# A change to a kernel

A Trainium2 kernel in raw Bass. Each change is traced through the code before it is run; then its result is given, and at the end why.

## The inputs

The reference program's inputs, by name, type and shape:

~~~text
x: float32 [16, 128, 128]
ctx_1024: float32 [16, 128, 128]
L0_xattn_Wq: float32 [128, 128]
L0_xattn_bq: float32 [128]
L0_xattn_Wk: float32 [128, 128]
L0_xattn_bk: float32 [128]
L0_xattn_Wv: float32 [128, 128]
L0_xattn_bv: float32 [128]
L0_xattn_Wo: float32 [128, 128]
L0_xattn_bo: float32 [128]
L0_ffn_router_w: float32 [128, 8]
L0_ffn_router_b: float32 [8]
L0_ffn_w1: float32 [8, 128, 1024]
L0_ffn_b1: float32 [8, 1024]
L0_ffn_w2: float32 [8, 512, 128]
L0_ffn_b2: float32 [8, 128]
~~~

## The kernel

This version passes the check below. Parts that the changes do not touch are left out, as marked.

~~~python
import concourse.bass as bass
from concourse import mybir
from contextlib import ExitStack
B = 16
S = 128
D = 128
HEADS = 16
HD = D // HEADS
E = 8
F = 512
PAIRS = B // 2
TOKENS = B * S
TILES = TOKENS // S + E - 1
TOKEN_COL, EXPERT_COL = 2 * D, 2 * D + 1
WIDTH = 2 * D + 2
NO_TOKEN = 2 * TOKENS
FIRST = 4
PARTS = 3
SLOTS = 6
ROWS = SLOTS * HD
DEPTH = 64
HALF = HEADS // 2
EPS = 1e-5
def xattn_ffn(nc, x, ctx_in, columns, row_vectors, w1, b1, w2, b2, out):
    f32, bf16, f16 = mybir.dt.float32, mybir.dt.bfloat16, mybir.dt.float16
    i32, u32 = mybir.dt.int32, mybir.dt.uint32
    ALU = mybir.AluOpType
    ACT = mybir.ActivationFunctionType
    X = mybir.AxisListType.X
    qk_dram = nc.dram_tensor("qk_stacked", (PAIRS, 2, ROWS, 2, HALF, 2 * S), bf16).ap()
    tiles_dram = nc.dram_tensor("tile_rows", (TILES * S, WIDTH), f32).ap()
    with ExitStack() as stack:
        def sb(name, shape, dt=f32):
            return stack.enter_context(nc.sbuf_tensor(name, shape, dt))
        def sem(name):
            return stack.enter_context(nc.semaphore(name))
        ident = sb("ident", [128, 128])
        ident_bf = sb("ident_bf", [128, 128], bf16)
# ... lines 39 to 42 left out
        number = sb("number", [128, E])
        token_no = sb("token_no", [128, 2], i32)
        empty = sb("empty", [128, WIDTH])
        eps = sb("eps", [128, 1])
        power = sb("power", [128, B])
        columns_sb = sb("columns_sb", [128, 4 * D + E + 3])
        wq_sb, wk_sb, wv_sb, wo_sb = (columns_sb[:, k * D:(k + 1) * D] for k in range(4))
# ... lines 50 to 73 left out
        rowmax = [sb(f"rowmax{u}", [128, HEADS]) for u in range(2)]
        maxres = [sb(f"maxres{u}", [128, HEADS]) for u in range(2)]
        maxparts = [sb(f"maxparts{u}", [128, 2, 8, HALF], bf16) for u in range(2)]
        maxT = [sb(f"maxT{u}", [128, S], bf16) for u in range(2)]
# ... lines 78 to 80 left out
        rsum = sb("rsum", [128, HEADS])
        att = sb("att", [128, HEADS, HD])
        attT = sb("attT", [128, S])
        rows = sb("rows", [128, 4, WIDTH])
        stats2 = sb("stats2", [128, 6])
        mv2 = [sb(f"mv2{u}", [128, 2]) for u in range(2)]
        var2 = [sb(f"var2{u}", [128, 1]) for u in range(2)]
        rstd2 = [sb(f"rstd2{u}", [128, 1]) for u in range(2)]
        x2T = sb("x2T", [128, S])
        logits = sb("logits", [128, 2, E])
        top = sb("top", [128, 2, 8])
        topi = sb("topi", [128, 2, 8], u32)
        onehot = sb("onehot", [128, 2, E], bf16)
        seen = sb("seen", [128, E], bf16)
        filled = sb("filled", [128, E])
        current = sb("current", [128, E])
        another = sb("another", [128, E])
        origin = sb("origin", [128, E])
        handed_out = sb("handed_out", [128, 1])
        counts = sb("counts", [128, 3 * E])
        short = sb("short", [128, E])
        one_more = sb("one_more", [128, E])
        current_now = sb("current_now", [128, E])
        jump = sb("jump", [128, E])
        added = [sb(f"added{k}", [128, 4 + E]) for k in range(4)]
        grown = sb("grown", [128, E])
        in_new = sb("in_new", [128, 2, E])
        place = sb("place", [128, 2, E])
        placef = sb("placef", [128, 2])
        zero = sb("zero", [128, 2], u32)
        placei = sb("placei", [128, 2], u32)
        place_at = sb("place_at", [128, 2], u32)
        numbers = [sb(f"numbers{q}", [128, 1], u32) for q in range(4)]
        expert = [sb(f"expert{q}", [1, 1], u32) for q in range(4)]
# ... lines 115 to 123 left out
        bank = [stack.enter_context(nc.psum_tensor(f"bank{n}", [128, 512], f32)) for n in range(8)]
# ... lines 125 to 134 left out
        a_mm, max_ok, maxparts_ok, maxT_mm, maxT_ok = (
            sem(n) for n in ("a_mm", "max_ok", "maxparts_ok", "maxT_mm", "maxT_ok"))
        b_mm, probs_ok, vpad_ok, pv_mm, oT_ok, o_mm, att_ok, attT_mm, attT_ok, wo_mm = (
            sem(n) for n in ("b_mm", "probs_ok", "vpad_ok", "pv_mm", "oT_ok", "o_mm", "att_ok",
                             "attT_mm", "attT_ok", "wo_mm"))
        x2_var, x2_rstd, x2n_ok, x2T_mm, x2T_ok, lg_mm, lg_read = (
            sem(n) for n in ("x2_var", "x2_rstd", "x2n_ok", "x2T_mm", "x2T_ok", "lg_mm", "lg_read"))
        onehot_ok, rank_mm, rank_read, counts_ok, jump_ok, routed, wo_read = (
            sem(n) for n in ("onehot_ok", "rank_mm", "rank_read", "counts_ok", "jump_ok", "routed", "wo_read"))
        tiles_empty = sem("tiles_empty")
        placed = [sem("placed0"), sem("placed1")]
        loaded = [sem(f"loaded{q}") for q in range(4)]
# ... lines 147 to 151 left out
        N_IN_FFN = 3 * E + 1
        def wait(eng, s, value):
            if isinstance(value, int) and value <= 0:
                return
            eng.wait_ge(s, value)
        def run_front(eng, ahead, step, depth=1, before_last=lambda: None):
            for k in range(depth):
                ahead(k, k % 2)
            for k in range(2):
                ahead(k + depth, (k + depth) % 2)
                step(k, k % 2, 0)
            with eng.Fori(1, PAIRS // 2 - 1) as i:
                for u in range(2):
                    ahead(2 * i + u + depth, (u + depth) % 2)
                    step(2 * i + u, u, i)
            for k in range(PAIRS - 2, PAIRS):
                if k + depth < PAIRS:
                    ahead(k + depth, (k + depth) % 2)
                if k == PAIRS - 1:
                    before_last()
                step(k, k % 2, k // 2)
        def slot(slot_fn, b):
            slot_fn(b, b // 2, b % 2, b // 2 % 2, 0 <= b < B, b + 1 < B, 1 <= b <= B, 2 <= b <= B + 1,
                    b % 2 == 0 and b >= 4)
        def run_slots(eng, slot_fn):
            for b in range(4):
                slot(slot_fn, b)
            with eng.Fori(1, B // 4 - 1) as i:
                for k in range(4):
                    slot_fn(4 * i + k, 2 * i + k // 2, k % 2, k // 2, True, True, True, True, k % 2 == 0)
            for b in range(B - 4, B + 3):
                slot(slot_fn, b)
        def run_tiles(eng, step_fn):
            def peeled(j):
                step_fn(j, j // 4, j % 4, lambda k: 0 <= j + k < TILES)
            for j in range(4):
                peeled(j)
            with eng.Fori(1, (TILES - 3) // 4) as i:
                for q in range(4):
                    step_fn(4 * i + q, i, q, lambda k: True)
            for j in range(4 * ((TILES - 3) // 4), TILES + 2):
                peeled(j)
# ... lines 194 to 198 left out
            def write_parts(pair, u):
                sp.wait_ge(parts_ok, 2 * pair + 2)
                dst = qk_dram[bass.ds(pair, 1), :, :, :, :, :].rearrange(
                    "o q (r d) p i t -> (d p i) (o q r) t", r=SLOTS)
                sp.dma_start(dst, parts[u][:, :, :]).then_inc(qk_out[u], 16)
            def load_qk(pair, c):
                for h in range(2):
                    src = qk_dram[bass.ds(pair, 1), :, :, h, :, :].rearrange("o q k i t -> k (o q) (i t)")
                    dst = qk[c][64 * h:64 * h + ROWS, :, :, :].rearrange("k q i t -> k q (i t)")
                    sp.dma_start(dst, src).then_inc(qk_in, 16)
            def load_expert(e):
                sp.dma_start(w1_sb[:, bass.ds(e * (2 * F), 2 * F)],
                             w1[bass.ds(e, 1), :, :].rearrange("o p f -> (o p) f")).then_inc(in_ffn, 16)
                sp.dma_start(w2_sb[:, bass.ds(e * F, F)].rearrange("p (c d) -> p c d", d=D),
                             w2[bass.ds(e, 1), :, :].rearrange("o (c p) d -> p (o c) d", p=128)
                             ).then_inc(in_ffn, 16)
                sp.dma_start(b1_sb[:, bass.ds(e * (2 * F), 2 * F)],
                             b1[bass.ds(e, 1), :].rearrange("o f -> (o f)").partition_broadcast(128)
                             ).then_inc(in_ffn, 16)
# ... lines 218 to 232 left out
            def slot_fn(b, p, u, c, now, nxt, prev, prev2, route):
                if now and u == 0 and not (isinstance(p, int) and p in (0, PAIRS - 1)):
                    sp.wait_ge(qk_in, 32 * (p + 1))
                    wait(sp, b_mm, 4 * b)
                    load_qk(p + 1, 1 - c)
                if now and u == 1:
                    load_expert(p)
                if isinstance(b, int) and b == B - 1:
                    sp.dma_start(b2_sb[:, :], b2.partition_broadcast(128)).then_inc(in_ffn, 16)
            run_slots(sp, slot_fn)
            def load_tile(j, q):
                sp.dma_start(got[q][:, :], tiles_dram[bass.ds(j * S, S), :]).then_inc(loaded[q], 16)
# ... lines 245 to 248 left out
            def step_fn(j, i, q, has):
                if has(3):
                    wait(sp, gotT_mm, j)
                    wait(sp, base_ok, j)
                    load_tile(j + 3, (q + 3) % 4)
            run_tiles(sp, step_fn)
        @block.gpsimd
        def _(pool):
# ... lines 257 to 291 left out
            for h in range(2):
                for a in range(PARTS):
# ... lines 294 to 297 left out
                    pool.drain()
            g.tensor_copy(ident_bf[:, :], ident[:, :]).then_inc(consts, 1)
            with pool.Fori(0, PAIRS // 2) as i:
                for u in range(2):
                    pair = 2 * i + u
                    pool.wait_ge(high_ok, pair + 1)
                    g.tensor_tensor(resid[u][:, :, :], qkf[u][:, :, :], parts[u][:, 0::SLOTS, :],
                                    ALU.subtract).then_inc(resid_ok, 1)
            pool.wait_ge(obias_ready, 1)
            pool.wait_ge(v_ok, PAIRS)
            def hand_out(p):
                pool.wait_ge(counts_ok, p - 1)
                g.tensor_tensor(short[:, :], counts[:, 2 * E:3 * E], filled[:, :], ALU.subtract)
                g.tensor_copy(current_now[:, :], current[:, :])
                pool.drain()
                g.tensor_scalar(one_more[:, :], short[:, :], 0.0, float(S), ALU.is_gt, ALU.mult)
                g.tensor_scalar(another[:, :], short[:, :], float(S), float(S), ALU.is_gt, ALU.mult)
                pool.drain()
                g.tensor_tensor(added[0][:, 4:], one_more[:, :], another[:, :], ALU.add)
                g.tensor_scalar(grown[:, :], short[:, :], 0.0, None, ALU.is_gt)
                pool.drain()
                g.tensor_tensor(added[1][:, 4:], added[0][:, 4:], added[0][:, 3:3 + E], ALU.add)
                g.tensor_tensor(filled[:, :], filled[:, :], added[0][:, 4:], ALU.add)
                pool.drain()
                g.tensor_tensor(added[2][:, 4:], added[1][:, 4:], added[1][:, 2:2 + E], ALU.add)
                g.tensor_tensor(origin[:, :], filled[:, :], current[:, :], ALU.add)
                pool.drain()
                g.tensor_tensor(added[3][:, 4:], added[2][:, 4:], added[2][:, 0:E], ALU.add)
                g.tensor_scalar(origin[:, :], origin[:, :], handed_out[:, 0:1], None, ALU.subtract)
                pool.drain()
                g.tensor_tensor(jump[:, :], added[3][:, 4:], origin[:, :], ALU.subtract).then_inc(jump_ok, 1)
                g.tensor_tensor(handed_out[:, :], handed_out[:, :], added[3][:, 3 + E:4 + E], ALU.add)
                pool.drain()
                g.tensor_tensor(grown[:, :], grown[:, :], jump[:, :], ALU.mult)
                pool.drain()
                g.tensor_tensor(current[:, :], current[:, :], grown[:, :], ALU.add)
            def scatter_rows(q, c):
                pool.wait_ge(routed, q + 1)
                g.tensor_tensor(place_at[:, :], placei[:, :], zero[:, :], ALU.add)
                pool.drain()
                for k in range(2):
                    g.indirect_dma_start(tiles_dram[:, :], bass.IndirectOffsetOnAxis(place_at[:, k:k + 1], 0),
                                         rows[:, 2 * c + k, :], None).then_inc(placed[k], 16)
            def slot_fn(b, p, u, c, now, nxt, prev, prev2, route):
                if nxt:
# ... lines 343 to 346 left out
                if now:
                    xb = xb_all[:, bass.ds(b, 1), :].rearrange("t o d -> t (o d)")
                    g.tensor_tensor(xb, xb, obias[:, :], ALU.add).then_inc(xb_ready, 1)
                if route:
                    hand_out(p)
                if prev:
                    w = 1 - u
                    row = rows[:, 2 * c if u else 2 * (1 - c) + 1, :]
                    pool.wait_ge(x2_var, b)
                    g.tensor_tensor(var2[w][:, :], mv2[w][:, 1:2], eps[:, :], ALU.add)
                    pool.drain()
                    g.tensor_tensor(rstd2[w][:, :], var2[w][:, :], power[:, 0:1], ALU.pow)
                    pool.drain()
                    g.tensor_scalar(row[:, D:2 * D], row[:, 0:D], mv2[w][:, 0:1], rstd2[w][:, 0:1],
                                    ALU.subtract, ALU.mult).then_inc(x2n_ok, 1)
                if route:
                    scatter_rows(p - 2, c)
            slot(slot_fn, -1)
# ... lines 365 to 367 left out
            def note_expert(j, i, q, used):
                pool.wait_ge(loaded[q], 16 * (i + 1))
                wait(pool, y_mm, used)
                g.tensor_tensor(expert[q][:, :], got[q][0:1, EXPERT_COL:WIDTH].bitcast(u32), zero[0:1, 0:1],
                                ALU.add).then_inc(expert_ok, 1)
            note_expert(0, 0, 0, 0)
            def step_fn(j, i, q, has):
                if has(1):
                    note_expert(j + 1, i + (q + 1) // 4, (q + 1) % 4, j - 2)
                if has(0):
# ... lines 378 to 384 left out
                    g.tensor_tensor(base[q][:, :], got[q][:, 0:D], b2_sb[:, bass.ds(e * D, D)],
                                    ALU.add).then_inc(base_ok, 1)
                elif has(-2):
                    pool.wait_ge(final_ok, j - 1)
# ... lines 389 to 397 left out
        def _(act):
# ... lines 399 to 403 left out
            def evac_T(pair, u):
                act.wait_ge(T_mm, pair + 1)
                wait(act, V_mm, pair - 1)
                a.copy(stagedT[u][:, :], bank[u][:, :]).then_inc(T_ok, 1)
            def evac_P(pair, u, half):
                act.wait_ge(P_mm, pair + 1)
                wait(act, resid_ok, pair - 1)
                a.activation(qkf[u][:, 0, :], bank[2 + u][:, 0:2 * S], ACT.Identity, bias=bq_sb[:, 0:1])
                a.activation(qkf[u][:, 1, :], bank[2 + u][:, 2 * S:4 * S], ACT.Identity,
                             bias=bk_sb[:, 0:1]).then_inc(qkf_ok, 1)
                act.wait_ge(qkf_ok, pair + 1)
                wait(act, qk_out[u], 16 * half)
                a.copy(parts[u][:, 0::SLOTS, :], qkf[u][:, :, :]).then_inc(high_ok, 1)
                act.wait_ge(V_mm, pair + 1)
                a.copy(v_all[:, bass.ds(2 * pair, 2), :].rearrange("k b d -> k (b d)"),
                       bank[4 + u][:, 0:2 * D]).then_inc(v_ok, 1)
            def slot_fn(b, p, u, c, now, nxt, prev, prev2, route):
                def exps(f):
                    act.wait_ge(b_mm, 4 * b + f + 1)
                    wait(act, pv_mm, 4 * b + f - 3)
                    a.activation(probsT[f][:, :], bank[2 + f % 2][:, :], ACT.Exp,
                                 scale=float(HD) ** -0.5).then_inc(probs_ok, 1)
# ... lines 426 to 428 left out
                if prev2:
                    act.wait_ge(x2T_mm, b - 1)
                    wait(act, lg_mm, b - 2)
                    a.copy(x2T[:, :], bank[7][:, 0:S]).then_inc(x2T_ok, 1)
                if prev:
                    act.wait_ge(attT_mm, b)
                    wait(act, wo_mm, b - 1)
                    a.copy(attT[:, :], bank[6][:, 0:S]).then_inc(attT_ok, 1)
                if nxt:
                    act.wait_ge(maxT_mm, b + 2)
                    a.copy(maxT[1 - u][:, :], bank[6][:, 0:S // 2].bitcast(bf16)).then_inc(maxT_ok, 1)
                if now:
                    act.wait_ge(pv_mm, 4 * b + 4)
                    wait(act, o_mm, b)
                    a.copy(oT[:, :], bank[4][:, :]).then_inc(oT_ok, 1)
            run_front(act, evac_T, evac_P, before_last=lambda: slot(slot_fn, -1))
            run_slots(act, slot_fn)
            def step_fn(j, i, q, has):
                u = q % 2
                if has(1):
                    act.wait_ge(gotT_mm, j + 2)
                    wait(act, h_mm, j)
                    a.copy(gotT[1 - u][:, :], bank[6][:, 0:S]).then_inc(gotT_ok, 1)
                if has(0):
                    act.wait_ge(gate_ok, j + 1)
                    wait(act, hid_ok, j - 1)
                    a.activation(sig[u][:, :], gate[u][:, :], ACT.Sigmoid).then_inc(sig_ok, 1)
                if has(-1):
                    act.wait_ge(hidT_mm, j)
                    wait(act, y_mm, j - 2)
                    a.copy(hidT[1 - u][:, :], bank[5 - u][:, :]).then_inc(hidT_ok, 1)
            act.wait_ge(gotT_mm, 1)
            a.copy(gotT[0][:, :], bank[6][:, 0:S]).then_inc(gotT_ok, 1)
            run_tiles(act, step_fn)
        @block.vector
        def _(dve):
# ... lines 465 to 474 left out
            dve.wait_ge(in_w, 32)
            v.tensor_scalar(bv_cols[:, :], ones[:, :], bv_sb[:, 0:1], None, ALU.mult).then_inc(bv_ready, 1)
            dve.wait_ge(in_ctx, 16)
            dve.wait_ge(x_rstd, 1)
            def stage(pair, u):
                wait(dve, T_mm, pair - 1)
                if isinstance(pair, int) and 2 * pair == FIRST:
                    dve.wait_ge(x_rstd, 2)
                for k in range(2):
                    b = bass.ds(2 * pair + k, 1)
                    v.tensor_scalar(staged[u][:, k, :], x_all[:, b, :].rearrange("t o d -> t (o d)"),
                                    mv1[:, b, 0:1].rearrange("t o d -> t (o d)"), rstd1[:, b],
                                    ALU.subtract, ALU.mult)
                v.tensor_copy(staged[u][:, 2:4, :], ctx_all[:, bass.ds(2 * pair, 2), :]).then_inc(staged_ok, 1)
            def split(pair, u, half):
                s = parts[u]
                dve.wait_ge(high_ok, pair + 1)
                dve.wait_ge(resid_ok, pair + 1)
                v.tensor_copy(s[:, 1::SLOTS, :], resid[u][:, :, :])
                v.tensor_copy(s[:, 3:5, :], s[:, 0:1, :].to_broadcast([128, 2, 2 * S]))
                v.tensor_copy(s[:, 8:12:3, :], s[:, 6:7, :].to_broadcast([128, 2, 2 * S]))
                dve.drain()
                v.tensor_tensor(s[:, 2:11:8, :], resid[u][:, :, :], s[:, 1::SLOTS, :], ALU.subtract
                                ).then_inc(parts_ok, 1)
                v.tensor_copy(s[:, 5:10:4, :], s[:, 1::SLOTS, :]).then_inc(parts_ok, 1)
            def slot_fn(b, p, u, c, now, nxt, prev, prev2, route):
                w = 1 - u
                def maxes(f):
                    dve.wait_ge(a_mm, 4 * b + f + 5)
                    v.tensor_reduce(rowmax[w][:, 4 * f:4 * f + 4],
                                    bank[f % 2][:, :].rearrange("t (j k) -> t j k", j=4), X, ALU.max
                                    ).then_inc(max_ok, 1)
                def take_ranks():
                    dve.wait_ge(rank_mm, p - 1)
                    v.tensor_copy(counts[:, :], bank[6][:, 0:3 * E]).then_inc(rank_read, 1)
                    dve.drain()
                    v.tensor_tensor(in_new[:, :, :], counts[:, 0:2 * E].rearrange("t (k e) -> t k e", k=2),
                                    filled[:, :].unsqueeze(1).to_broadcast([128, 2, E]), ALU.is_ge
                                    ).then_inc(counts_ok, 1)
                if nxt:
                    for f in range(4):
                        maxes(f)
                        if f == 1 and route:
                            take_ranks()
                if route and not nxt:
                    take_ranks()
                mp = maxparts[w]
                top_in = rowmax[w][:, :].rearrange("t (p i) -> t p i", p=2)
                res = maxres[w][:, :].rearrange("t (p i) -> t p i", p=2)
                o = bank[5][:, :].rearrange("t (h c) -> t h c", c=32)
                dve.drain()
                if nxt:
                    v.tensor_copy(mp[:, :, 0, :], top_in)
                if prev:
                    dve.wait_ge(o_mm, b)
                    v.reciprocal(rsum[:, :], o[:, :, HD])
                dve.drain()
                if nxt:
                    v.tensor_tensor(res, top_in, mp[:, :, 0, :], ALU.subtract)
                if prev:
                    wait(dve, attT_mm, b - 1)
                    v.tensor_tensor(att[:, :, :], o[:, :, 0:HD],
                                    rsum[:, :].unsqueeze(2).to_broadcast([128, HEADS, HD]),
                                    ALU.mult).then_inc(att_ok, 1)
                if nxt:
                    dve.drain()
                    v.tensor_copy(mp[:, :, 1, :], res)
                    dve.drain()
                    v.tensor_tensor(mp[:, :, 2, :], res, mp[:, :, 1, :], ALU.subtract).then_inc(maxparts_ok, 1)
                if prev:
                    if u == 1:
                        wait(dve, placed[0], 16 * (p - 1))
                        wait(dve, placed[1], 16 * (p - 1))
                    last_row = rows[:, 2 * c if u else 2 * (1 - c) + 1, :]
                    dve.wait_ge(wo_mm, b)
                    dve.wait_ge(xb_ready, b)
                    v.tensor_tensor(last_row[:, 0:D], bank[7][:, 0:D],
                                    xb_all[:, bass.ds(b - 1, 1), :].rearrange("t o d -> t (o d)"), ALU.add
                                    ).then_inc(wo_read, 1)
                    dve.drain()
                    v.bn_stats(stats2[:, :], last_row[:, 0:D])
                    dve.drain()
                    v.bn_aggr(mv2[w][:, :], stats2[:, :]).then_inc(x2_var, 1)
                if prev2:
                    dve.wait_ge(lg_mm, b - 1)
                    v.tensor_tensor(logits[:, u, :], bank[5][:, 0:E], rb_sb[:, :], ALU.add).then_inc(lg_read, 1)
                    if u == 1:
                        dve.drain()
                        for k in range(2):
                            v.max(top[:, k, :], logits[:, k, :])
                        dve.drain()
                        for k in range(2):
                            v.max_index(topi[:, k, :], top[:, k, :], logits[:, k, :])
                        dve.drain()
                        v.tensor_tensor(onehot[:, :, :], number[:, :].unsqueeze(1).to_broadcast([128, 2, E]),
                                        topi[:, :, 0:1].to_broadcast([128, 2, E]), ALU.is_equal
                                        ).then_inc(onehot_ok, 1)
                if route:
                    ranks = counts[:, 0:2 * E].rearrange("t (k e) -> t k e", k=2)
                    over_pair = lambda a: a[:, :].unsqueeze(1).to_broadcast([128, 2, E])
                    meta = rows[:, 2 * c:2 * c + 2, :]
                    v.tensor_tensor(seen[:, :], seen[:, :], onehot[:, 0, :], ALU.add)
                    v.tensor_copy(meta[:, :, TOKEN_COL:EXPERT_COL].bitcast(u32), token_no[:, :].unsqueeze(2))
                    v.tensor_copy(meta[:, :, EXPERT_COL:WIDTH].bitcast(u32), topi[:, :, 0:1])
                    dve.wait_ge(jump_ok, p - 1)
                    v.tensor_tensor(place[:, :, :], ranks, over_pair(current_now), ALU.add)
                    dve.drain()
                    v.tensor_tensor(in_new[:, :, :], in_new[:, :, :], over_pair(jump), ALU.mult)
                    v.tensor_tensor(seen[:, :], seen[:, :], onehot[:, 1, :], ALU.add)
                    v.tensor_scalar(token_no[:, :], token_no[:, :], 2 * S, None, ALU.add)
                    dve.drain()
                    v.tensor_tensor(place[:, :, :], place[:, :, :], in_new[:, :, :], ALU.add)
                    dve.drain()
                    v.tensor_tensor(place[:, :, :], place[:, :, :], onehot[:, :, :], ALU.mult)
                    dve.drain()
                    v.tensor_reduce(placef[:, :], place[:, :, :], X, ALU.add)
                    dve.drain()
                    v.tensor_copy(placei[:, :], placef[:, :]).then_inc(routed, 1)
            run_front(dve, stage, split, depth=2, before_last=lambda: slot(slot_fn, -1))
            dve.wait_ge(obias_mm, 1)
            v.tensor_tensor(obias[:, :], bank[6][:, 0:D], bo_sb[:, :], ALU.add).then_inc(obias_ready, 1)
            run_slots(dve, slot_fn)
            dve.wait_ge(in_ffn, 16 * N_IN_FFN)
            dve.wait_ge(expert_ok, 1)
            def step_fn(j, i, q, has):
                u = q % 2
                if has(0):
                    e = dve.value_load(expert[q][0:1, 0:1].bitcast(i32), min_val=0, max_val=E - 1)
                    dve.wait_ge(h_mm, j + 1)
                    v.tensor_tensor(gate[u][:, :], bank[1 + 2 * u][:, :],
                                    b1_sb[:, bass.ds(e * (2 * F) + F, F)], ALU.add).then_inc(gate_ok, 1)
                    v.tensor_tensor(up[u][:, :], bank[2 * u][:, :],
                                    b1_sb[:, bass.ds(e * (2 * F), F)], ALU.add).then_inc(up_ok, 1)
                if has(-2):
                    k = (q - 2) % 4
                    dve.wait_ge(y_mm, j - 1)
                    dve.wait_ge(base_ok, j - 1)
                    v.tensor_tensor(final[k][:, :], bank[7][:, 0:D], base[k][:, :], ALU.add).then_inc(final_ok, 1)
                if has(0):
                    if has(1):
# ... lines 615 to 617 left out
                    wait(dve, hidT_mm, j - 1)
                    v.tensor_tensor(hid[u][:, :], up[u][:, :], sig[u][:, :], ALU.mult).then_inc(hid_ok, 1)
            run_tiles(dve, step_fn)
        @block.tensor
        def _(pe):
# ... lines 623 to 625 left out
            def transposes(pair, u):
                pe.wait_ge(staged_ok, pair + 1)
                wait(pe, T_ok, pair - 1)
                for k in range(4):
                    last = t.transpose(bank[u][:, k * S:(k + 1) * S], staged[u][:, k, :], ident[:, :])
                last.then_inc(T_mm, 1)
            def project(pair, u, half):
                pe.wait_ge(T_ok, pair + 1)
                wait(pe, qkf_ok, pair - 1)
                t.matmul(bank[2 + u][:, 0:2 * S], wq_sb[:, :], stagedT[u][:, 0:2 * S], start=True, stop=True)
                t.matmul(bank[2 + u][:, 2 * S:4 * S], wk_sb[:, :], stagedT[u][:, 2 * S:4 * S],
                         start=True, stop=True).then_inc(P_mm, 1)
                wait(pe, v_ok, pair - 1)
                for k in range(2):
                    last = t.matmul(bank[4 + u][:, k * D:(k + 1) * D], stagedT[u][:, (2 + k) * S:(3 + k) * S],
                                    wv_sb[:, :], start=True, stop=True)
                last.then_inc(V_mm, 1)
            def slot_fn(b, p, u, c, now, nxt, prev, prev2, route):
# ... lines 644 to 646 left out
                def scores_for_max(f):
                    if f == 0 and u == 1:
                        pe.wait_ge(qk_in, 32 * (p + 2))
                    wait(pe, max_ok, 4 * b + f + 3)
                    lo = 64 * (f // 2)
                    for j in range(4):
                        i = 4 * (f % 2) + j
                        last = t.matmul(bank[f % 2][:, j * S:(j + 1) * S], next_qk[lo:lo + DEPTH, 0, i, :],
                                        next_qk[lo:lo + DEPTH, 1, i, :], start=True, stop=True)
                    last.then_inc(a_mm, 1)
                def scores_T(f):
                    if f == 0:
                        pe.wait_ge(maxT_ok, b + 1)
                    wait(pe, probs_ok, 4 * b + f - 1)
                    lo = 64 * (f // 2)
                    for j in range(4):
                        i = 4 * (f % 2) + j
                        dst = bank[2 + f % 2][:, j * S:(j + 1) * S]
                        t.matmul(dst, this_qk[lo:lo + DEPTH, 1, i, :], this_qk[lo:lo + DEPTH, 0, i, :],
                                 start=True, stop=False)
                        last = t.matmul(dst, pick[:, 4 * f + j:4 * f + j + 1].to_broadcast([128, S]), maxT[u][:, :],
                                        start=False, stop=True)
                    last.then_inc(b_mm, 1)
                def times_v(f):
                    pe.wait_ge(probs_ok, 4 * b + f + 1)
                    if f == 0:
                        pe.wait_ge(vpad_ok, b + 1)
                    for j in range(4):
                        last = t.matmul(bank[4][32 * j:32 * j + 32, f * S:(f + 1) * S], vpad[u][:, 4 * f + j, :],
                                        probsT[f][:, j * S:(j + 1) * S], start=True, stop=True)
                    last.then_inc(pv_mm, 1)
                def back_to_queries():
                    pe.wait_ge(oT_ok, b)
                    wait(pe, lg_read, b - 2)
                    for f in range(4):
                        last = t.transpose(bank[5][:, f * S:(f + 1) * S], oT[:, f * S:(f + 1) * S], ident[:, :])
                    last.then_inc(o_mm, 1)
                def ranks():
                    pe.wait_ge(onehot_ok, p - 1)
                    r = bank[6]
                    t.matmul(r[:, 0:E], below[:, :], onehot[:, 0, :], start=True, stop=False)
                    t.matmul(r[:, 0:E], ones_bf[:, :], seen[:, :], start=False, stop=True)
                    t.matmul(r[:, E:2 * E], below[:, :], onehot[:, 1, :], start=True, stop=False)
                    t.matmul(r[:, E:2 * E], ones_bf[:, :], onehot[:, 0, :], start=False, stop=False)
                    t.matmul(r[:, E:2 * E], ones_bf[:, :], seen[:, :], start=False, stop=True)
                    for k in range(2):
                        t.matmul(r[:, 2 * E:3 * E], ones_bf[:, :], onehot[:, k, :], start=(k == 0), stop=False)
                    t.matmul(r[:, 2 * E:3 * E], ones_bf[:, :], seen[:, :], start=False, stop=True
                             ).then_inc(rank_mm, 1)
                if now:
                    scores_T(0)
                if nxt:
                    scores_for_max(0)
                if route:
                    ranks()
                if now:
                    scores_T(1)
                if nxt:
# ... lines 705 to 712 left out
                    scores_for_max(3)
                if now:
                    times_v(0)
                    scores_T(3)
                    times_v(1)
                if prev2:
                    pe.wait_ge(x2n_ok, b - 1)
                    wait(pe, wo_read, b - 1)
                    t.transpose(bank[7][:, 0:S], rows[:, 2 * (1 - c) + u, D:2 * D], ident[:, :]).then_inc(x2T_mm, 1)
                if now:
                    times_v(2)
                if prev:
                    pe.wait_ge(att_ok, b)
                    if route:
                        pe.wait_ge(rank_read, p - 1)
                    t.transpose(bank[6][:, 0:S], att[:, :, :].rearrange("t h c -> t (h c)"),
                                ident[:, :]).then_inc(attT_mm, 1)
                if prev2:
                    pe.wait_ge(x2T_ok, b - 1)
                    if not prev:
                        pe.wait_ge(lg_read, b - 2)
                    t.matmul(bank[5][:, 0:E], x2T[:, :], rw_sb[:, :], start=True, stop=True).then_inc(lg_mm, 1)
                if now:
                    times_v(3)
                if prev:
                    pe.wait_ge(attT_ok, b)
                    t.matmul(bank[7][:, 0:D], attT[:, :], wo_sb[:, :], start=True, stop=True).then_inc(wo_mm, 1)
                if nxt:
                    pe.wait_ge(maxparts_ok, b + 2)
                    t.transpose(bank[6][:, 0:S // 2].bitcast(bf16), maxparts[w][:, :, :, :].rearrange(
                        "t p a i -> t (p a i)"), ident_bf[:, :]).then_inc(maxT_mm, 1)
            def first_scores():
                pe.wait_ge(T_ok, PAIRS)
                pe.wait_ge(consts, 2)
                slot(slot_fn, -1)
            run_front(pe, transposes, project, before_last=first_scores)
            pe.wait_ge(maxT_ok, 1)
            pe.wait_ge(bv_ready, 1)
            t.matmul(bank[6][:, 0:D], bv_cols[:, :], wo_sb[:, :], start=True, stop=True).then_inc(obias_mm, 1)
            pe.wait_ge(qkf_ok, PAIRS)
            pe.wait_ge(v_ok, PAIRS)
# ... lines 754 to 756 left out
            def tile_T(j, q, i):
                pe.wait_ge(loaded[q], 16 * (i + 1))
                t.transpose(bank[6][:, 0:S], got[q][:, D:2 * D], ident[:, :]).then_inc(gotT_mm, 1)
# ... lines 760 to 790 left out
def kernel(x, ctx_1024, L0_xattn_Wq, L0_xattn_bq, L0_xattn_Wk, L0_xattn_bk, L0_xattn_Wv, L0_xattn_bv,
# ... lines 792 to 809 left out
    args = [nc.dram_tensor(n, a.shape, mybir.dt.from_np(a.dtype), kind="ExternalInput").ap()
            for n, a in arrays.items()]
    out = nc.dram_tensor("out", (TOKENS, D), mybir.dt.float32, kind="ExternalOutput").ap()
# ... lines 813 to 816 left out
~~~

## The check

Each version is built for the chip and then run in the instruction-level simulator with its race detector on. The run must end, and the outputs must be finite and agree with the reference within bounds. A version can fail by a data race, a semaphore race, a deadlock, NaN or inf, wrong values, a read of memory that it has not written, or a refusal by the build. The simulator fills memory that was never written with NaN and refuses most reads of bytes that still belong to an earlier tile.

## Change 1, to the kernel above

~~~diff
--- before.py
+++ after.py
@@ -100,15 +100,12 @@
         counts = sb("counts", [128, 3 * E])
         short = sb("short", [128, E])
         one_more = sb("one_more", [128, E])
-        current_now = sb("current_now", [128, E])
         jump = sb("jump", [128, E])
         added = [sb(f"added{k}", [128, 4 + E]) for k in range(4)]
         grown = sb("grown", [128, E])
         in_new = sb("in_new", [128, 2, E])
         place = sb("place", [128, 2, E])
-        placef = sb("placef", [128, 2])
         zero = sb("zero", [128, 2], u32)
-        placei = sb("placei", [128, 2], u32)
         place_at = sb("place_at", [128, 2], u32)
         numbers = [sb(f"numbers{q}", [128, 1], u32) for q in range(4)]
         expert = [sb(f"expert{q}", [1, 1], u32) for q in range(4)]
@@ -139,8 +136,8 @@
                              "attT_mm", "attT_ok", "wo_mm"))
         x2_var, x2_rstd, x2n_ok, x2T_mm, x2T_ok, lg_mm, lg_read = (
             sem(n) for n in ("x2_var", "x2_rstd", "x2n_ok", "x2T_mm", "x2T_ok", "lg_mm", "lg_read"))
-        onehot_ok, rank_mm, rank_read, counts_ok, jump_ok, routed, wo_read = (
-            sem(n) for n in ("onehot_ok", "rank_mm", "rank_read", "counts_ok", "jump_ok", "routed", "wo_read"))
+        onehot_ok, rank_mm, rank_read, meta_ok, wo_read = (
+            sem(n) for n in ("onehot_ok", "rank_mm", "rank_read", "meta_ok", "wo_read"))
         tiles_empty = sem("tiles_empty")
         placed = [sem("placed0"), sem("placed1")]
         loaded = [sem(f"loaded{q}") for q in range(4)]
@@ -306,13 +303,17 @@
             pool.wait_ge(obias_ready, 1)
             pool.wait_ge(v_ok, PAIRS)
             def hand_out(p):
-                pool.wait_ge(counts_ok, p - 1)
+                ranks = counts[:, 0:2 * E].rearrange("t (k e) -> t k e", k=2)
+                over_pair = lambda a: a[:, :].unsqueeze(1).to_broadcast([128, 2, E])
+                pool.wait_ge(rank_read, p - 1)
                 g.tensor_tensor(short[:, :], counts[:, 2 * E:3 * E], filled[:, :], ALU.subtract)
-                g.tensor_copy(current_now[:, :], current[:, :])
+                g.tensor_tensor(in_new[:, :, :], ranks, over_pair(filled), ALU.subtract)
+                g.tensor_tensor(place[:, :, :], ranks, over_pair(current), ALU.add)
                 pool.drain()
                 g.tensor_scalar(one_more[:, :], short[:, :], 0.0, float(S), ALU.is_gt, ALU.mult)
                 g.tensor_scalar(another[:, :], short[:, :], float(S), float(S), ALU.is_gt, ALU.mult)
                 pool.drain()
+                g.tensor_scalar(in_new[:, :, :], in_new[:, :, :], 0.0, None, ALU.is_ge)
                 g.tensor_tensor(added[0][:, 4:], one_more[:, :], another[:, :], ALU.add)
                 g.tensor_scalar(grown[:, :], short[:, :], 0.0, None, ALU.is_gt)
                 pool.drain()
@@ -325,15 +326,23 @@
                 g.tensor_tensor(added[3][:, 4:], added[2][:, 4:], added[2][:, 0:E], ALU.add)
                 g.tensor_scalar(origin[:, :], origin[:, :], handed_out[:, 0:1], None, ALU.subtract)
                 pool.drain()
-                g.tensor_tensor(jump[:, :], added[3][:, 4:], origin[:, :], ALU.subtract).then_inc(jump_ok, 1)
+                g.tensor_tensor(jump[:, :], added[3][:, 4:], origin[:, :], ALU.subtract)
                 g.tensor_tensor(handed_out[:, :], handed_out[:, :], added[3][:, 3 + E:4 + E], ALU.add)
                 pool.drain()
+                g.tensor_tensor(in_new[:, :, :], in_new[:, :, :], over_pair(jump), ALU.mult)
                 g.tensor_tensor(grown[:, :], grown[:, :], jump[:, :], ALU.mult)
                 pool.drain()
+                g.tensor_tensor(place[:, :, :], place[:, :, :], in_new[:, :, :], ALU.add)
                 g.tensor_tensor(current[:, :], current[:, :], grown[:, :], ALU.add)
+                pool.drain()
+                g.tensor_tensor(place[:, :, :], place[:, :, :], onehot[:, :, :], ALU.mult)
+                for n in (4, 2, 1):
+                    pool.drain()
+                    if n == 1:
+                        pool.wait_ge(meta_ok, p - 1)
+                    g.tensor_tensor(place[:, :, 0:n], place[:, :, 0:n], place[:, :, n:2 * n], ALU.add)
             def scatter_rows(q, c):
-                pool.wait_ge(routed, q + 1)
-                g.tensor_tensor(place_at[:, :], placei[:, :], zero[:, :], ALU.add)
+                g.tensor_copy(place_at[:, :].unsqueeze(2), place[:, :, 0:1])
                 pool.drain()
                 for k in range(2):
                     g.indirect_dma_start(tiles_dram[:, :], bass.IndirectOffsetOnAxis(place_at[:, k:k + 1], 0),
@@ -351,14 +360,10 @@
                     hand_out(p)
                 if prev:
                     w = 1 - u
-                    row = rows[:, 2 * c if u else 2 * (1 - c) + 1, :]
                     pool.wait_ge(x2_var, b)
                     g.tensor_tensor(var2[w][:, :], mv2[w][:, 1:2], eps[:, :], ALU.add)
                     pool.drain()
-                    g.tensor_tensor(rstd2[w][:, :], var2[w][:, :], power[:, 0:1], ALU.pow)
-                    pool.drain()
-                    g.tensor_scalar(row[:, D:2 * D], row[:, 0:D], mv2[w][:, 0:1], rstd2[w][:, 0:1],
-                                    ALU.subtract, ALU.mult).then_inc(x2n_ok, 1)
+                    g.tensor_tensor(rstd2[w][:, :], var2[w][:, :], power[:, 0:1], ALU.pow).then_inc(x2_rstd, 1)
                 if route:
                     scatter_rows(p - 2, c)
             slot(slot_fn, -1)
@@ -436,7 +441,7 @@
                     a.copy(attT[:, :], bank[6][:, 0:S]).then_inc(attT_ok, 1)
                 if nxt:
                     act.wait_ge(maxT_mm, b + 2)
-                    a.copy(maxT[1 - u][:, :], bank[6][:, 0:S // 2].bitcast(bf16)).then_inc(maxT_ok, 1)
+                    a.copy(maxT[1 - u][:, :], bank[7][:, 0:S // 2].bitcast(bf16)).then_inc(maxT_ok, 1)
                 if now:
                     act.wait_ge(pv_mm, 4 * b + 4)
                     wait(act, o_mm, b)
@@ -504,92 +509,83 @@
                     v.tensor_reduce(rowmax[w][:, 4 * f:4 * f + 4],
                                     bank[f % 2][:, :].rearrange("t (j k) -> t j k", j=4), X, ALU.max
                                     ).then_inc(max_ok, 1)
-                def take_ranks():
-                    dve.wait_ge(rank_mm, p - 1)
-                    v.tensor_copy(counts[:, :], bank[6][:, 0:3 * E]).then_inc(rank_read, 1)
+                if nxt:
+                    maxes(0)
+                    maxes(1)
+                if prev:
+                    dve.wait_ge(o_mm, b)
+                    o = bank[5][:, :].rearrange("t (h c) -> t h c", c=32)
+                    v.reciprocal(rsum[:, :], o[:, :, HD])
+                if prev2:
+                    dve.wait_ge(x2_rstd, b - 1)
+                    row = rows[:, 2 * (1 - c) + u, :]
+                    v.tensor_scalar(row[:, D:2 * D], row[:, 0:D], mv2[u][:, 0:1], rstd2[u][:, 0:1],
+                                    ALU.subtract, ALU.mult).then_inc(x2n_ok, 1)
+                if prev:
                     dve.drain()
-                    v.tensor_tensor(in_new[:, :, :], counts[:, 0:2 * E].rearrange("t (k e) -> t k e", k=2),
-                                    filled[:, :].unsqueeze(1).to_broadcast([128, 2, E]), ALU.is_ge
-                                    ).then_inc(counts_ok, 1)
-                if nxt:
-                    for f in range(4):
-                        maxes(f)
-                        if f == 1 and route:
-                            take_ranks()
-                if route and not nxt:
-                    take_ranks()
-                mp = maxparts[w]
-                top_in = rowmax[w][:, :].rearrange("t (p i) -> t p i", p=2)
-                res = maxres[w][:, :].rearrange("t (p i) -> t p i", p=2)
-                o = bank[5][:, :].rearrange("t (h c) -> t h c", c=32)
-                dve.drain()
-                if nxt:
-                    v.tensor_copy(mp[:, :, 0, :], top_in)
-                if prev:
-                    dve.wait_ge(o_mm, b)
-                    v.reciprocal(rsum[:, :], o[:, :, HD])
-                dve.drain()
-                if nxt:
-                    v.tensor_tensor(res, top_in, mp[:, :, 0, :], ALU.subtract)
-                if prev:
                     wait(dve, attT_mm, b - 1)
                     v.tensor_tensor(att[:, :, :], o[:, :, 0:HD],
                                     rsum[:, :].unsqueeze(2).to_broadcast([128, HEADS, HD]),
                                     ALU.mult).then_inc(att_ok, 1)
-                if nxt:
-                    dve.drain()
+                if route:
+                    dve.wait_ge(rank_mm, p - 1)
+                    v.tensor_copy(counts[:, :], bank[6][:, 0:3 * E]).then_inc(rank_read, 1)
+                if nxt:
+                    maxes(2)
+                    maxes(3)
+                mp = maxparts[w]
+                top_in = rowmax[w][:, :].rearrange("t (p i) -> t p i", p=2)
+                res = maxres[w][:, :].rearrange("t (p i) -> t p i", p=2)
+                meta = rows[:, 2 * c:2 * c + 2, :]
+                dve.drain()
+                if nxt:
+                    v.tensor_copy(mp[:, :, 0, :], top_in)
+                if route:
+                    v.tensor_tensor(seen[:, :], seen[:, :], onehot[:, 0, :], ALU.add)
+                dve.drain()
+                if nxt:
+                    v.tensor_tensor(res, top_in, mp[:, :, 0, :], ALU.subtract)
+                if route:
+                    v.tensor_tensor(seen[:, :], seen[:, :], onehot[:, 1, :], ALU.add)
+                    v.tensor_copy(meta[:, :, TOKEN_COL:EXPERT_COL].bitcast(u32), token_no[:, :].unsqueeze(2))
+                dve.drain()
+                if nxt:
                     v.tensor_copy(mp[:, :, 1, :], res)
+                if route:
+                    v.tensor_copy(meta[:, :, EXPERT_COL:WIDTH].bitcast(u32), topi[:, :, 0:1]).then_inc(meta_ok, 1)
+                    v.tensor_scalar(token_no[:, :], token_no[:, :], 2 * S, None, ALU.add)
+                if nxt:
                     dve.drain()
                     v.tensor_tensor(mp[:, :, 2, :], res, mp[:, :, 1, :], ALU.subtract).then_inc(maxparts_ok, 1)
                 if prev:
+                    last_row = rows[:, 2 * c if u else 2 * (1 - c) + 1, :]
                     if u == 1:
                         wait(dve, placed[0], 16 * (p - 1))
                         wait(dve, placed[1], 16 * (p - 1))
-                    last_row = rows[:, 2 * c if u else 2 * (1 - c) + 1, :]
                     dve.wait_ge(wo_mm, b)
                     dve.wait_ge(xb_ready, b)
-                    v.tensor_tensor(last_row[:, 0:D], bank[7][:, 0:D],
+                    v.tensor_tensor(last_row[:, 0:D], bank[6][:, 0:D],
                                     xb_all[:, bass.ds(b - 1, 1), :].rearrange("t o d -> t (o d)"), ALU.add
                                     ).then_inc(wo_read, 1)
-                    dve.drain()
-                    v.bn_stats(stats2[:, :], last_row[:, 0:D])
-                    dve.drain()
-                    v.bn_aggr(mv2[w][:, :], stats2[:, :]).then_inc(x2_var, 1)
                 if prev2:
                     dve.wait_ge(lg_mm, b - 1)
                     v.tensor_tensor(logits[:, u, :], bank[5][:, 0:E], rb_sb[:, :], ALU.add).then_inc(lg_read, 1)
-                    if u == 1:
-                        dve.drain()
-                        for k in range(2):
-                            v.max(top[:, k, :], logits[:, k, :])
-                        dve.drain()
-                        for k in range(2):
-                            v.max_index(topi[:, k, :], top[:, k, :], logits[:, k, :])
-                        dve.drain()
-                        v.tensor_tensor(onehot[:, :, :], number[:, :].unsqueeze(1).to_broadcast([128, 2, E]),
-                                        topi[:, :, 0:1].to_broadcast([128, 2, E]), ALU.is_equal
-                                        ).then_inc(onehot_ok, 1)
-                if route:
-                    ranks = counts[:, 0:2 * E].rearrange("t (k e) -> t k e", k=2)
-                    over_pair = lambda a: a[:, :].unsqueeze(1).to_broadcast([128, 2, E])
-                    meta = rows[:, 2 * c:2 * c + 2, :]
-                    v.tensor_tensor(seen[:, :], seen[:, :], onehot[:, 0, :], ALU.add)
-                    v.tensor_copy(meta[:, :, TOKEN_COL:EXPERT_COL].bitcast(u32), token_no[:, :].unsqueeze(2))
-                    v.tensor_copy(meta[:, :, EXPERT_COL:WIDTH].bitcast(u32), topi[:, :, 0:1])
-                    dve.wait_ge(jump_ok, p - 1)
-                    v.tensor_tensor(place[:, :, :], ranks, over_pair(current_now), ALU.add)
+                dve.drain()
+                if prev:
+                    v.bn_stats(stats2[:, :], last_row[:, 0:D])
+                if prev2 and u == 1:
+                    for k in range(2):
+                        v.max(top[:, k, :], logits[:, k, :])
+                dve.drain()
+                if prev:
+                    v.bn_aggr(mv2[w][:, :], stats2[:, :]).then_inc(x2_var, 1)
+                if prev2 and u == 1:
+                    for k in range(2):
+                        v.max_index(topi[:, k, :], top[:, k, :], logits[:, k, :])
                     dve.drain()
-                    v.tensor_tensor(in_new[:, :, :], in_new[:, :, :], over_pair(jump), ALU.mult)
-                    v.tensor_tensor(seen[:, :], seen[:, :], onehot[:, 1, :], ALU.add)
-                    v.tensor_scalar(token_no[:, :], token_no[:, :], 2 * S, None, ALU.add)
-                    dve.drain()
-                    v.tensor_tensor(place[:, :, :], place[:, :, :], in_new[:, :, :], ALU.add)
-                    dve.drain()
-                    v.tensor_tensor(place[:, :, :], place[:, :, :], onehot[:, :, :], ALU.mult)
-                    dve.drain()
-                    v.tensor_reduce(placef[:, :], place[:, :, :], X, ALU.add)
-                    dve.drain()
-                    v.tensor_copy(placei[:, :], placef[:, :]).then_inc(routed, 1)
+                    v.tensor_tensor(onehot[:, :, :], number[:, :].unsqueeze(1).to_broadcast([128, 2, E]),
+                                    topi[:, :, 0:1].to_broadcast([128, 2, E]), ALU.is_equal
+                                    ).then_inc(onehot_ok, 1)
             run_front(dve, stage, split, depth=2, before_last=lambda: slot(slot_fn, -1))
             dve.wait_ge(obias_mm, 1)
             v.tensor_tensor(obias[:, :], bank[6][:, 0:D], bo_sb[:, :], ALU.add).then_inc(obias_ready, 1)
@@ -683,6 +679,8 @@
                     last.then_inc(o_mm, 1)
                 def ranks():
                     pe.wait_ge(onehot_ok, p - 1)
+                    if prev:
+                        pe.wait_ge(wo_read, b - 1)
                     r = bank[6]
                     t.matmul(r[:, 0:E], below[:, :], onehot[:, 0, :], start=True, stop=False)
                     t.matmul(r[:, 0:E], ones_bf[:, :], seen[:, :], start=False, stop=True)
@@ -717,12 +715,12 @@
                     times_v(1)
                 if prev2:
                     pe.wait_ge(x2n_ok, b - 1)
-                    wait(pe, wo_read, b - 1)
                     t.transpose(bank[7][:, 0:S], rows[:, 2 * (1 - c) + u, D:2 * D], ident[:, :]).then_inc(x2T_mm, 1)
                 if now:
                     times_v(2)
                 if prev:
                     pe.wait_ge(att_ok, b)
+                    wait(pe, wo_read, b - 1)
                     if route:
                         pe.wait_ge(rank_read, p - 1)
                     t.transpose(bank[6][:, 0:S], att[:, :, :].rearrange("t h c -> t (h c)"),
@@ -732,15 +730,15 @@
                     if not prev:
                         pe.wait_ge(lg_read, b - 2)
                     t.matmul(bank[5][:, 0:E], x2T[:, :], rw_sb[:, :], start=True, stop=True).then_inc(lg_mm, 1)
+                if nxt:
+                    pe.wait_ge(maxparts_ok, b + 2)
+                    t.transpose(bank[7][:, 0:S // 2].bitcast(bf16), maxparts[w][:, :, :, :].rearrange(
+                        "t p a i -> t (p a i)"), ident_bf[:, :]).then_inc(maxT_mm, 1)
                 if now:
                     times_v(3)
                 if prev:
                     pe.wait_ge(attT_ok, b)
-                    t.matmul(bank[7][:, 0:D], attT[:, :], wo_sb[:, :], start=True, stop=True).then_inc(wo_mm, 1)
-                if nxt:
-                    pe.wait_ge(maxparts_ok, b + 2)
-                    t.transpose(bank[6][:, 0:S // 2].bitcast(bf16), maxparts[w][:, :, :, :].rearrange(
-                        "t p a i -> t (p a i)"), ident_bf[:, :]).then_inc(maxT_mm, 1)
+                    t.matmul(bank[6][:, 0:D], attT[:, :], wo_sb[:, :], start=True, stop=True).then_inc(wo_mm, 1)
             def first_scores():
                 pe.wait_ge(T_ok, PAIRS)
                 pe.wait_ge(consts, 2)
~~~

### Trace

1. The diff, in order.
   - Buffers: `current_now`, `placef` and `placei` go.
   - Semaphores: `counts_ok`, `jump_ok` and `routed` go; `meta_ok` is new.
   - `hand_out`: waits on `rank_read` and now computes `in_new` and `place` on gpsimd, with a halving sum over E=8.
   - `scatter_rows`: loses its wait and copies `place[:, :, 0:1]` into `place_at`.
   - Pool `prev`: stops after the power and increments `x2_rstd`; the normalisation moves to vector.
   - ACT: reads `maxT` from bank 7.
   - Vector slot: reordered; `counts`, `seen`, metadata, `bn_stats` and `max` interleaved; wo is read from bank 6.
   - PE: `ranks` waits for `wo_read`; the maxT transpose goes to bank 7 before `times_v(3)`; the wo product goes to bank 6.

2. Do the x2 statistics keep their order? In slot b pool raises `x2_rstd` to b, and vector in slot b waits for b-1.
   - Slot 2: vector waits for 1, given by pool in slot 1.
   - Slot 9: it waits for 8. Slot 17: it waits for 16.
   - In slot b-1 pool's w equals the u of slot b, so `mv2[u]` and `rstd2[u]` match.
   - Rewriting `rstd2[w]` in pool slot b follows `x2_var` >= b, which vector raises after its slot b-1 read. Closed.

3. Does the moved normalisation use the right row? In slot 4 (u=0, c=0) it takes row 2; slot 3 (u=1, c=1) wrote `2 * c` = row 2. In slot 5 (u=1, c=0) it takes row 3; slot 4 wrote `2 * (1 - c) + 1` = row 3. PE waits `x2n_ok` >= b-1, the value of this slot's increment. The rows agree.

4. Bank 7: can the x2T transpose overwrite maxT before ACT reads it? The maxT transpose of slot b is read with `maxT_ok` at b+2, and slot b+1 begins with `scores_T(0)`, which waits for b+2. In slots 16 and 17 there is no `now`, but the last maxT transpose is in slot 14 and slot 15 waited for it. In the other direction, maxT follows `pe.wait_ge(x2T_ok, b - 1)`. Slots -1, 0 and 1 have no x2T. Bank 7 is ordered.

5. Bank 6: attT, wo and ranks share it. The wo matmul follows `attT_ok` >= b, so ACT has read attT. `ranks` in slots 4 to 16 waits `wo_read` >= b-1. In slot 18 `prev` is false, but `onehot_ok` >= 8 comes from vector slot 17, after the slot 16 wo read and its drains. The attT transpose waits for `wo_read` and `rank_read`. Closed by those waits.

6. Could the new waits form a cycle? In slot b vector takes `maxes(0)`, `maxes(1)`, `o_mm`, `x2_rstd`, then ranks, then `maxes(2)` and `maxes(3)`. PE's `scores_for_max(3)` needs only `max_ok` 4b+6, from `maxes(1)`. PE's `ranks` needs only slot b-1 results. The maxT transpose needs `maxparts_ok`, which comes before vector's wo wait. Part of the PE and ACT slots is left out (lines 644 to 646, 705 to 712, 426 to 428). No cycle is seen in the printed lines.

7. Who protects `counts` and `onehot` from vector while pool reads them? Vector rewrites `onehot` in odd slots. In slot 5 it first waits `placed` >= 16, from the slot 4 scatter, which follows `hand_out`. In slot 17 `prev` is false, so no `placed` wait runs; but it waits `x2_rstd` >= 16, raised in pool slot 16 after `hand_out(8)`, with a drain between. `counts` in slot 18 is behind that same wait. For reads, pool waits `rank_read` >= p-1, which follows `rank_mm` and so `onehot_ok`. Covered.

8. Metadata and `seen`: the token column is copied, then a drain, then the expert column raises `meta_ok`. Pool waits for it before the final sum, so both columns and the earlier x2n writes have landed. `seen` changes only after `rank_mm`, and its two adds have a drain between. `token_no` is read, drained, then raised. In order.

9. Pool arithmetic: `place` starts as ranks + current, `in_new` as ranks - filled; each is drained before its next use. The sums with n = 4, 2, 1 have `pool.drain()` before each add, reducing eight columns to column 0. Only one onehot column is nonzero, so this gives the same place as the removed reduction. All operands are SBUF, legal for gpsimd. The f32 to u32 copy receives whole numbers. Values are right if ordered.

10. What orders the last add before its reader? The writer is `g.tensor_tensor(place[:, :, 0:n], ...)` with n = 1, and nothing follows it in `hand_out`. The reader is `g.tensor_copy(place_at[:, :].unsqueeze(2), place[:, :, 0:1])`, the first line of `scatter_rows`. In slot 4 `prev` is true, so between them come `wait_ge(x2_var, 4)`, an add, `pool.drain()` and the power: ordered. Slots 6 to 16, the loop included, are alike.

11. Slot 18: `for b in range(B - 4, B + 3)` ends at b = 18. `route` is `b % 2 == 0 and b >= 4`, true; `prev` is `1 <= b <= B`, false; `now` and `nxt` are false. Pool therefore runs `hand_out(9)` and goes directly to `scatter_rows(7, 1)`. The drain of step 10 lies inside `if prev:` and is gone. `meta_ok` is waited for before the last add, and the add increments nothing. The removed `pool.wait_ge(routed, q + 1)` had stood before a read of vector's `placei`; no wait replaces it.

12. Is program order on gpsimd enough? The Trainium skill says that consecutive Pool instructions form no barrier between the Q7 cores, and that a dependency across cores needs a completion wait. Here each core reads its own partitions, so hardware staleness is not established. This kernel nevertheless drains pool between every other printed dependent pair in `hand_out` and `scatter_rows`, and even ACT waits on its own `qkf_ok` before reading `qkf`. Under a race detector that models completion separately from issue, the slot 18 write of `place` and its read are an unordered pair.

13. Weighing: banks, rows, counts and semaphore values hold. The one access that nothing orders is the read of `place[:, :, 0:1]` in slot 18, straight behind its writer, and it occurs on every schedule. The forecast is a data race on `place` in the last routing slot; the only doubt is whether the detector accepts issue order on gpsimd.

Verdict before the run: it fails with a data race (chance of passing: 12 in 100).

### Result

The version failed with a data race.

~~~text
RaceCondition: Single-core race (core 0)
READ(place) without proper synchronization with prior op WRITE(place) which is Pool instruction #330, but this READ is only synchronized with Pool instructions through #329.
Prior Instruction I-795 :  PL TensorTensor wait:S[meta_ok]>=8 out=[dt.float32@place_set:[[16, 128], [8, 2]]] in=[dt.float32@place_set:[[16, 128], [8, 2]], dt.float32@place_set+1:[[16, 128], [8, 2]]] op=AluOpType.add 
Current Instruction I-796 :  PL TensorCopy out=[dt.uint32@place_at_set:[[2, 128], [1, 2]]] in=[dt.float32@place_set:[[16, 128], [8, 2]]] 
~~~

## Trying a fix

Steps 10 to 12 found it: Pool #330 (I-795) is slot 18's n = 1 add, after `meta_ok` >= 8, and I-796 is the `place_at` copy, synchronized only through #329. A drain heading `scatter_rows` supplies the missing completion on every path.

~~~diff
--- before.py
+++ after.py
@@ -343,4 +343,5 @@
                     g.tensor_tensor(place[:, :, 0:n], place[:, :, 0:n], place[:, :, n:2 * n], ALU.add)
             def scatter_rows(q, c):
+                pool.drain()
                 g.tensor_copy(place_at[:, :].unsqueeze(2), place[:, :, 0:1])
                 pool.drain()
~~~

The drain stands outside `if prev:`, so in slot 18 the n = 1 add completes before the copy reads `place`. It adds no semaphore count and waits only on earlier Pool work, so it brings no cycle. The later drain still orders `place_at` before the scatters. The remaining risk is a second fault hidden by this stop, in the tile phase or in left-out lines; the printed handshakes up to slot 18 look ordered. Chance of passing: 90 in 100.

The patched version passed the check.

The run confirms that a drain ahead of the `place_at` copy cures the fault: no other race, deadlock or wrong value showed behind it. The patched version was not run on a chip. The whole change stays. In slots 4 to 16 the drain inside `if prev:` already separates the pair, so there the new one is more than needed: the copy can no longer overlap the `rstd2` power. A drain only where `prev` is false is an untried alternative.

## Why change 1 failed

The deciding rule comes from the message: issue order on Pool does not order a read behind a write; a drain or a wait must.

Before the change, vector drained between its dependent steps on `place`, and `routed` covered `placei`.

Harm on a chip is unclear: both operands start at partition 0, so each core rereads its own partitions. The Trainium skill's GPSIMD Engine Reference describes stale bytes where a Pool instruction reads partitions that a different core wrote in the preceding one.

The trace in hindsight. Step 11 decided it, by running the tail to b = 18 and finding that the drain credited in step 10 lies inside `if prev:`. Steps 10 and 11 hold. The first result settles the doubt of steps 12 and 13: the detector does not accept Pool issue order. Step 6 rested partly on left-out PE and ACT lines; the patched version ran to its end, so no deadlock showed there.

To carry over. When a change puts a producer and its reader on one Pool queue and drops the semaphore between them, find the drain or the completion wait that separates them on each path, the last peeled slots above all, where a guard such as `if prev:` can remove the code that held it.
